# Expert phase: the stores of the expert result rows move from the sync queue to the GpSimd queue

A Trainium2 kernel in raw Bass, reviewed for correctness before it was run.

## The reference

~~~python
import numpy as np
import jax
import jax.numpy as jnp
def _softmax(x, axis=-1):
    return jax.nn.softmax(x, axis=axis)
def _gelu(x):
    return jax.nn.gelu(x, approximate=True)
def _silu(x):
    return jax.nn.silu(x)
def _sigmoid(x):
    return jax.nn.sigmoid(x)
def _layernorm(x, axis=-1, eps=1e-05):
    m = jnp.mean(x, axis=axis, keepdims=True)
    v = jnp.var(x, axis=axis, keepdims=True)
    return (x - m) / jnp.sqrt(v + eps)
def _scatter_add(tgt, idx, src, axis=0):
    return tgt.at[idx].add(src)
def _segment_sum(src, seg, n):
    return jax.ops.segment_sum(src, seg, n)
kernel_name = 'mk_gps_d1_gnn_r8_54e721'
def setup_inputs(seed: int=0):
    np.random.seed(seed)
    _w = jnp.asarray
    def _rec_inputs():
        import jax
        import jax.numpy as jnp
        _gk = jax.random.key(seed)
        x = -8.776e-05 + 1 * jax.random.normal(jax.random.fold_in(_gk, 1), (6250, 256), jnp.float32)
        src = jax.random.randint(jax.random.fold_in(_gk, 2), (100000,), 0, 6250, jnp.int32)
        dst = jax.random.randint(jax.random.fold_in(_gk, 3), (100000,), 0, 6250, jnp.int32)
        _o = jnp.argsort(dst, stable=True)
        src = src[_o]
        dst = dst[_o]
        return (x, src, dst)
    x, src, dst = _rec_inputs()
    def _L0_gnn_setup():
        import jax, jax.numpy as jnp
        import numpy as np
        N = 2500
        E = 40000
        HID = 256
        H = 4
        D = HID // H
        FF = 4 * HID
        def _layernorm(x, g, b, eps=1e-05):
            mu = jnp.mean(x, axis=-1, keepdims=True)
            var = jnp.var(x, axis=-1, keepdims=True)
            return (x - mu) * jax.lax.rsqrt(var + eps) * g + b
        def _transformer_conv(x, edge_index, Wq, bq, Wk, bk, Wv, bv, Wskip, bskip):
            src, dst = (edge_index[0], edge_index[1])
            n = x.shape[0]
            q = (x @ Wq + bq).reshape(n, H, D)
            k = (x @ Wk + bk).reshape(n, H, D)
            v = (x @ Wv + bv).reshape(n, H, D)
            qi = q[dst]
            kj = k[src]
            vj = v[src]
            alpha = jnp.sum(qi * kj, axis=-1) / jnp.sqrt(jnp.float32(D))
            m = jax.ops.segment_max(alpha, dst, num_segments=n)
            ex = jnp.exp(alpha - m[dst])
            denom = jax.ops.segment_sum(ex, dst, num_segments=n)
            a = ex / (denom[dst] + 1e-16)
            out = jax.ops.segment_sum(a[..., None] * vj, dst, num_segments=n)
            out = out.reshape(n, H * D)
            return out + x @ Wskip + bskip
        key = jax.random.key(seed)
        ks = jax.random.split(key, 20)
        w = lambda i, sh: jax.random.normal(ks[i], sh, dtype=jnp.float32) * 0.02
        return {'x': jax.random.normal(ks[0], (N, HID), dtype=jnp.float32), 'edge_index': jax.random.randint(ks[1], (2, E), 0, N, dtype=jnp.int64), 'Wq': w(2, (HID, HID)), 'bq': jnp.zeros((HID,), jnp.float32), 'Wk': w(3, (HID, HID)), 'bk': jnp.zeros((HID,), jnp.float32), 'Wv': w(4, (HID, HID)), 'bv': jnp.zeros((HID,), jnp.float32), 'Wskip': w(5, (HID, HID)), 'bskip': jnp.zeros((HID,), jnp.float32), 'ln1_g': jnp.ones((HID,), jnp.float32), 'ln1_b': jnp.zeros((HID,), jnp.float32), 'W1': w(6, (HID, FF)), 'b1': jnp.zeros((FF,), jnp.float32), 'W2': w(7, (FF, HID)), 'b2': jnp.zeros((HID,), jnp.float32), 'ln2_g': jnp.ones((HID,), jnp.float32), 'ln2_b': jnp.zeros((HID,), jnp.float32)}
    _L0_gnn_all = _L0_gnn_setup()
    _L0_gnn_in = {k: v for k, v in _L0_gnn_all.items() if k in ('Wq', 'bq', 'Wk', 'bk', 'Wv', 'bv', 'Wskip', 'bskip', 'ln1_g', 'ln1_b', 'W1', 'b1', 'W2', 'b2', 'ln2_g', 'ln2_b')}
    del _L0_gnn_all
    def _L0_mix_setup():
        import jax, jax.numpy as jnp
        import numpy as np
        HEADS = 8
        DIM_HEAD = 32
        SCALE = DIM_HEAD ** (-0.5)
        EPS = 1e-05
        def _layernorm_gamma(x, gamma):
            mu = jnp.mean(x, axis=-1, keepdims=True)
            var = jnp.var(x, axis=-1, keepdims=True)
            return (x - mu) * jax.lax.rsqrt(var + EPS) * gamma
        key = jax.random.key(seed)
        k1, k2, k3 = jax.random.split(key, 3)
        B, N, D = (8, 2048, 256)
        hidden = HEADS * DIM_HEAD
        x = jax.random.normal(k1, (B, N, D), dtype=jnp.float32)
        Wqkv = jax.random.normal(k2, (D, 3 * hidden), dtype=jnp.float32) * D ** (-0.5)
        Wout = jax.random.normal(k3, (hidden, D), dtype=jnp.float32) * hidden ** (-0.5)
        gamma = jnp.ones((D,), dtype=jnp.float32)
        return {'x': x, 'Wqkv': Wqkv, 'Wout': Wout, 'gamma': gamma}
    _L0_mix_all = _L0_mix_setup()
    _L0_mix_in = {k: v for k, v in _L0_mix_all.items() if k in ('Wqkv', 'Wout', 'gamma')}
    del _L0_mix_all
    def _L0_ffn_setup():
        import jax, jax.numpy as jnp
        import numpy as np
        NUM_EXPERTS = 8
        TOP_K = 2
        B, S, D = (8, 1024, 256)
        def _moe(tokens, router_w, w1, b1, w2, b2):
            N = tokens.shape[0]
            E = router_w.shape[0]
            logits = tokens.astype(jnp.float32) @ router_w.astype(jnp.float32).T
            probs = jax.nn.softmax(logits, axis=-1)
            rw, re = jax.lax.top_k(probs, TOP_K)
            if TOP_K > 1:
                rw = rw / jnp.maximum(rw.sum(-1, keepdims=True), 1e-12)
            rw = rw.astype(tokens.dtype)
            combine = jnp.zeros((N, E), tokens.dtype).at[jnp.arange(N)[:, None], re].set(rw)
            out = tokens
            for e in range(E):
                h = jax.nn.gelu(tokens @ w1[e] + b1[e], approximate=False)
                y = h @ w2[e] + b2[e]
                out = out + combine[:, e:e + 1] * y
            return out
        key = jax.random.key(seed)
        ks = jax.random.split(key, 4)
        scale = 1.0 / np.sqrt(D).astype(np.float32)
        return {'input_embeddings': jax.random.normal(ks[0], (B, S, D), jnp.float32), 'router_w': jax.random.normal(ks[1], (NUM_EXPERTS, D), jnp.float32) * scale, 'w1': jax.random.normal(ks[2], (NUM_EXPERTS, D, D), jnp.float32) * scale, 'b1': jnp.zeros((NUM_EXPERTS, D), jnp.float32), 'w2': jax.random.normal(ks[3], (NUM_EXPERTS, D, D), jnp.float32) * scale, 'b2': jnp.zeros((NUM_EXPERTS, D), jnp.float32)}
    _L0_ffn_all = _L0_ffn_setup()
    _L0_ffn_in = {k: v for k, v in _L0_ffn_all.items() if k in ('router_w', 'w1', 'b1', 'w2', 'b2')}
    del _L0_ffn_all
    return {'x': x, 'src': src, 'dst': dst, 'L0_gnn_Wq': _L0_gnn_in['Wq'], 'L0_gnn_bq': _L0_gnn_in['bq'], 'L0_gnn_Wk': _L0_gnn_in['Wk'], 'L0_gnn_bk': _L0_gnn_in['bk'], 'L0_gnn_Wv': _L0_gnn_in['Wv'], 'L0_gnn_bv': _L0_gnn_in['bv'], 'L0_gnn_Wskip': _L0_gnn_in['Wskip'], 'L0_gnn_bskip': _L0_gnn_in['bskip'], 'L0_gnn_ln1_g': _L0_gnn_in['ln1_g'], 'L0_gnn_ln1_b': _L0_gnn_in['ln1_b'], 'L0_gnn_W1': _L0_gnn_in['W1'], 'L0_gnn_b1': _L0_gnn_in['b1'], 'L0_gnn_W2': _L0_gnn_in['W2'], 'L0_gnn_b2': _L0_gnn_in['b2'], 'L0_gnn_ln2_g': _L0_gnn_in['ln2_g'], 'L0_gnn_ln2_b': _L0_gnn_in['ln2_b'], 'L0_mix_Wqkv': _L0_mix_in['Wqkv'], 'L0_mix_Wout': _L0_mix_in['Wout'], 'L0_mix_gamma': _L0_mix_in['gamma'], 'L0_ffn_router_w': _L0_ffn_in['router_w'], 'L0_ffn_w1': _L0_ffn_in['w1'], 'L0_ffn_b1': _L0_ffn_in['b1'], 'L0_ffn_w2': _L0_ffn_in['w2'], 'L0_ffn_b2': _L0_ffn_in['b2']}
def reference(x, src, dst, L0_gnn_Wq, L0_gnn_bq, L0_gnn_Wk, L0_gnn_bk, L0_gnn_Wv, L0_gnn_bv, L0_gnn_Wskip, L0_gnn_bskip, L0_gnn_ln1_g, L0_gnn_ln1_b, L0_gnn_W1, L0_gnn_b1, L0_gnn_W2, L0_gnn_b2, L0_gnn_ln2_g, L0_gnn_ln2_b, L0_mix_Wqkv, L0_mix_Wout, L0_mix_gamma, L0_ffn_router_w, L0_ffn_w1, L0_ffn_b1, L0_ffn_w2, L0_ffn_b2):
    import jax
    import jax.numpy as jnp
    def _L0_gnn_ref(x, edge_index, Wq, bq, Wk, bk, Wv, bv, Wskip, bskip, ln1_g, ln1_b, W1, b1, W2, b2, ln2_g, ln2_b):
        import jax, jax.numpy as jnp
        import numpy as np
        N = 2500
        E = 40000
        HID = 256
        H = 4
        D = HID // H
        FF = 4 * HID
        def _layernorm(x, g, b, eps=1e-05):
            mu = jnp.mean(x, axis=-1, keepdims=True)
            var = jnp.var(x, axis=-1, keepdims=True)
            return (x - mu) * jax.lax.rsqrt(var + eps) * g + b
        def _transformer_conv(x, edge_index, Wq, bq, Wk, bk, Wv, bv, Wskip, bskip):
            src, dst = (edge_index[0], edge_index[1])
            n = x.shape[0]
            q = (x @ Wq + bq).reshape(n, H, D)
            k = (x @ Wk + bk).reshape(n, H, D)
            v = (x @ Wv + bv).reshape(n, H, D)
            qi = q[dst]
            kj = k[src]
            vj = v[src]
            alpha = jnp.sum(qi * kj, axis=-1) / jnp.sqrt(jnp.float32(D))
            m = jax.ops.segment_max(alpha, dst, num_segments=n)
            ex = jnp.exp(alpha - m[dst])
            denom = jax.ops.segment_sum(ex, dst, num_segments=n)
            a = ex / (denom[dst] + 1e-16)
            out = jax.ops.segment_sum(a[..., None] * vj, dst, num_segments=n)
            out = out.reshape(n, H * D)
            return out + x @ Wskip + bskip
        x_new = _transformer_conv(x, edge_index, Wq, bq, Wk, bk, Wv, bv, Wskip, bskip)
        h = _layernorm(x + x_new, ln1_g, ln1_b)
        ffn = jax.nn.gelu(h @ W1 + b1, approximate=False) @ W2 + b2
        return _layernorm(h + ffn, ln2_g, ln2_b)
    def _L0_mix_ref(x, Wqkv, Wout, gamma):
        import jax, jax.numpy as jnp
        import numpy as np
        HEADS = 8
        DIM_HEAD = 32
        SCALE = DIM_HEAD ** (-0.5)
        EPS = 1e-05
        def _layernorm_gamma(x, gamma):
            mu = jnp.mean(x, axis=-1, keepdims=True)
            var = jnp.var(x, axis=-1, keepdims=True)
            return (x - mu) * jax.lax.rsqrt(var + EPS) * gamma
        B, N, D = x.shape
        qkv = x @ Wqkv
        q, k, v = jnp.split(qkv, 3, axis=-1)
        def to_heads(t):
            return t.reshape(B, N, HEADS, DIM_HEAD).transpose(0, 2, 1, 3)
        q, k, v = map(to_heads, (q, k, v))
        q = jax.nn.softmax(q, axis=-1) * SCALE
        k = jax.nn.softmax(k, axis=2)
        context = jnp.einsum('bhnd,bhne->bhde', k, v)
        out = jnp.einsum('bhde,bhnd->bhne', context, q)
        out = out.transpose(0, 2, 1, 3).reshape(B, N, HEADS * DIM_HEAD)
        out = out @ Wout
        return _layernorm_gamma(out, gamma)
    def _L0_ffn_ref(input_embeddings, router_w, w1, b1, w2, b2):
        import jax, jax.numpy as jnp
        import numpy as np
        NUM_EXPERTS = 8
        TOP_K = 2
        B, S, D = (8, 1024, 256)
        def _moe(tokens, router_w, w1, b1, w2, b2):
            N = tokens.shape[0]
            E = router_w.shape[0]
            logits = tokens.astype(jnp.float32) @ router_w.astype(jnp.float32).T
            probs = jax.nn.softmax(logits, axis=-1)
            rw, re = jax.lax.top_k(probs, TOP_K)
            if TOP_K > 1:
                rw = rw / jnp.maximum(rw.sum(-1, keepdims=True), 1e-12)
            rw = rw.astype(tokens.dtype)
            combine = jnp.zeros((N, E), tokens.dtype).at[jnp.arange(N)[:, None], re].set(rw)
            out = tokens
            for e in range(E):
                h = jax.nn.gelu(tokens @ w1[e] + b1[e], approximate=False)
                y = h @ w2[e] + b2[e]
                out = out + combine[:, e:e + 1] * y
            return out
        b, s, d = input_embeddings.shape
        tokens = input_embeddings.reshape(b * s, d)
        return _moe(tokens, router_w, w1, b1, w2, b2).reshape(b, s, d)
    edge_index = jnp.stack([src, dst])
    xn = _layernorm(x, axis=-1)
    x = x + _L0_gnn_ref(xn, edge_index, L0_gnn_Wq, L0_gnn_bq, L0_gnn_Wk, L0_gnn_bk, L0_gnn_Wv, L0_gnn_bv, L0_gnn_Wskip, L0_gnn_bskip, L0_gnn_ln1_g, L0_gnn_ln1_b, L0_gnn_W1, L0_gnn_b1, L0_gnn_W2, L0_gnn_b2, L0_gnn_ln2_g, L0_gnn_ln2_b) + _L0_mix_ref(xn[None], L0_mix_Wqkv, L0_mix_Wout, L0_mix_gamma)[0]
    x = x + _L0_ffn_ref(_layernorm(x, axis=-1)[None], L0_ffn_router_w, L0_ffn_w1, L0_ffn_b1, L0_ffn_w2, L0_ffn_b2)[0]
    return x
_drawn_inputs = setup_inputs
def setup_inputs(seed=0):
    import zlib
    import numpy as np
    out = dict(_drawn_inputs(seed))
    spreads = {'L0_gnn_bq': (0.0, 0.8),
     'L0_gnn_bk': (0.0, 0.8),
     'L0_gnn_bv': (0.0, 0.1),
     'L0_gnn_bskip': (0.0, 0.1),
     'L0_gnn_ln1_g': (1.0, 0.2),
     'L0_gnn_ln1_b': (0.0, 0.1),
     'L0_gnn_b1': (0.0, 0.365),
     'L0_gnn_b2': (0.0, 0.1),
     'L0_gnn_ln2_g': (1.0, 0.2),
     'L0_gnn_ln2_b': (0.0, 0.1),
     'L0_mix_gamma': (1.0, 0.2),
     'L0_ffn_b1': (0.0, 0.494),
     'L0_ffn_b2': (0.0, 0.339)}
    factors = {'L0_gnn_Wq': 7.232, 'L0_gnn_Wk': 6.975}
    for name, (base, spread) in spreads.items():
        noise = np.random.default_rng([zlib.crc32(name.encode()), seed]).standard_normal(out[name].shape)
        drawn = base * np.exp(spread * noise) if base else spread * noise
        out[name] = jnp.asarray(drawn.astype(out[name].dtype))
    for name, factor in factors.items():
        out[name] = (out[name] * factor).astype(out[name].dtype)
    return out
~~~

## The kernel before

This version passed the check below.

Parts that the change does not touch are left out, as marked.

~~~python
import concourse.bass as bass
from concourse import mybir
from contextlib import ExitStack
F32 = mybir.dt.float32
BF16 = mybir.dt.bfloat16
I32 = mybir.dt.int32
U32 = mybir.dt.uint32
ALU = mybir.AluOpType
ACT = mybir.ActivationFunctionType
AX = mybir.AxisListType.X
N, D = 6250, 256
E = 100000
P = 125
NT = N // P
EG = 2 * P
NG = E // EG
H, HD = 4, D // 4
MH, MD = 8, D // 8
FF = 4 * D
NE = 8
KC = D // 128
NF = FF // 128
NGR = NT // 2
NSMALL = 8
CAP = N + P
ETILES = 2 * N // P + NE
SPARE = NE
GC = 4
GP = NG // GC
SPC = 8
NCH = 57
NSTEP = NCH * SPC
T = 2 * SPC
R = H * T
VH = HD + 1
SLOT = H * VH
RING = 3
NEG = -float(2 ** 100)
EPS = 1e-5
# ... lines 40 to 57 left out
def constants(nc, c, used):
    with ExitStack() as ctx:
        s_set = nc.alloc_semaphore("const_set")
# ... lines 61 to 75 left out
class Consts:
    def __init__(self, ctx, nc):
        def sb(name, shape, dt=F32):
            return ctx.enter_context(nc.sbuf_tensor(name, shape, dt))
# ... lines 80 to 99 left out
def node_phase(nc, c, used, x, w, kv_d, s1_d, qm_d):
    with ExitStack() as ctx:
        def sb(name, shape, dt=F32):
            return ctx.enter_context(nc.sbuf_tensor("n_" + name, shape, dt))
        def ps(name, shape=(128, 512)):
            return ctx.enter_context(nc.psum_tensor("n_" + name, list(shape), F32))
        def sem(name):
            used.append(nc.alloc_semaphore("n_" + name))
# ... lines 108 to 428 left out
class Chunk:
# ... lines 430 to 434 left out
    def within(self, low, high):
        return not isinstance(self.c, int) or low <= self.c < high
    def place(self, s):
        return (self.off * SPC + s) % RING
    def step(self, s):
# ... lines 440 to 449 left out
class Steps:
    def __init__(self, ctx, nc):
        def sb(name, shape, dt=F32):
            return ctx.enter_context(nc.sbuf_tensor("e_" + name, shape, dt))
# ... lines 454 to 459 left out
def step_tables(nc, c, st, src, dst):
    with ExitStack() as ctx:
        def sb(name, shape, dt=F32):
            return ctx.enter_context(nc.sbuf_tensor("t_" + name, shape, dt))
        def sem(name):
            return ctx.enter_context(nc.semaphore("t_" + name))
# ... lines 466 to 478 left out
        ps = [ctx.enter_context(nc.psum_tensor(f"t_ps{k}", [128, 512], F32)) for k in range(8)]
# ... lines 480 to 562 left out
def edge_phase(nc, c, st, kv_d):
    with ExitStack() as ctx:
        def sb(name, shape, dt=F32):
            return ctx.enter_context(nc.sbuf_tensor("e_" + name, shape, dt))
        def ps(name):
            return ctx.enter_context(nc.psum_tensor("e_" + name, [128, 512], F32))
        def sem(name):
            return ctx.enter_context(nc.semaphore("e_" + name))
# ... lines 571 to 610 left out
        S = {n: sem(n) for n in names}
        block = ctx.enter_context(nc.Block())
        @block.gpsimd
        def _(pool):
            def gather(k):
                for s in range(SPC):
# ... lines 617 to 621 left out
                    else:
                        wait(pool, S["weighted"], free)
                    pool.sem_inc(S["gather_go"], 1)
                    for j in range(2):
                        pool.indirect_dma_start(
# ... lines 627 to 761 left out
        def _(act):
            def weight(k, s):
                q = k.c * SPC + s
                act.wait_ge(S["ex"], k.c + 1)
                wait(act, S["summed"], q - RING + 1)
                w4 = wv[:, k.place(s), :, :].rearrange("p j (h v) -> p j h v", h=H)
                for j in range(2):
                    for h in range(H):
# ... lines 770 to 818 left out
        def _(pe):
# ... lines 820 to 834 left out
            def sum_step(k, s):
# ... lines 836 to 838 left out
                for j in range(2):
                    m = pe.matmul(pa[s % 2][0:P, 0:SLOT], oh[:, k.ring, s, j, :], wv[:, k.place(s), j, :],
                                  start=j == 0, stop=j == 1)
                m.then_inc(S["summed"], 1)
            idR = c.ident[0:R, 0:R]
            def softmax_stage(k, s):
                if s == 1:
# ... lines 846 to 848 left out
                    wait(pe, S["marksT"], k.c)
                    pe.sem_inc(S["turn_go"], 1)
                    pe.transpose(scoreT, masked[:, :, :].rearrange("p h t -> p (h t)"), c.ident[0:P, 0:P])
                    for f in range(2):
# ... lines 853 to 855 left out
                if s == 3:
                    pe.wait_ge(S["fwd_own"], k.c + 1)
                    pe.wait_ge(S["marksT"], k.c + 1)
                    pe.sem_inc(S["turn_go"], 1)
                    for a, col in enumerate((fwd[:, P - 1:P], mark_sum[:, 0:1], mark_sum[:, 1:2])):
                        m = pe.transpose(pR[:, a * R:(a + 1) * R], col, idR)
                    m.then_inc(S["ends"], 1)
                if s == 4:
                    pe.wait_ge(S["fwd_rows"], 3 * k.c + 3)
                    pe.sem_inc(S["turn_go"], 1)
                    pe.transpose(cinT[0], before[:, 0, :, :].rearrange("p h t -> p (h t)"), c.ident[0:1, 0:1]).then_inc(S["fwd_carry"], 1)
                if s == 5:
                    pe.wait_ge(S["bwd_own"], k.c + 1)
                    pe.sem_inc(S["turn_go"], 1)
                    pe.transpose(pR[:, 3 * R:4 * R], bwd[:, 0:1], idR).then_inc(S["starts"], 1)
                if s == 6:
                    pe.wait_ge(S["bwd_rows"], 3 * k.c + 3)
                    pe.sem_inc(S["turn_go"], 1)
                    pe.transpose(cinT[1], before[:, 1, :, :].rearrange("p h t -> p (h t)"), c.ident[0:1, 0:1]).then_inc(S["bwd_carry"], 1)
                if s == 7:
                    pe.wait_ge(S["shifted"], k.c + 1)
                    wait(pe, S["fixarg"], k.c)
                    pe.sem_inc(S["turn_go"], 1)
                    pe.transpose(pR[:, 4 * R:5 * R], bwd[:, 0:1], idR).then_inc(S["maxrow"], 1)
            def exp_back(k):
                pe.wait_ge(S["exped"], k.c + 1)
                wait(pe, S["ex"], k.c)
                pe.sem_inc(S["turn_go"], 1)
                pe.transpose(exT, seg[:, :], idR).then_inc(S["exT"], 1)
            def body(k):
# ... lines 886 to 907 left out
class Routed:
    def __init__(self, ctx, nc):
        def sb(name, shape, dt=F32):
            return ctx.enter_context(nc.sbuf_tensor("x_" + name, shape, dt))
# ... lines 912 to 914 left out
        self.choice = sb("choice", [P, NGR, 2, 2])
        self.place = sb("place", [P, NGR, 2, 2])
        self.result = sb("result", [P, NGR, 4], I32)
        self.placed = sb("placed", [P, NE])
        self.part = sb("part", [P, NE])
        self.zeros = sb("zeros", [P, D])
        self.loaded = ctx.enter_context(nc.semaphore("x_weights_in"))
        self.tok_d = nc.dram_tensor("token_rows", (NE * CAP + SPARE * P, D), F32, kind="Internal").ap()
        self.y_d = nc.dram_tensor("expert_rows", (ETILES * P, D), F32, kind="Internal").ap()
        self.base_d = nc.dram_tensor("base_rows", (N, D), F32, kind="Internal").ap()
def dense_phase(nc, c, xp, w, s1_d, qm_d):
    with ExitStack() as ctx:
        def sb(name, shape, dt=F32):
            return ctx.enter_context(nc.sbuf_tensor("d_" + name, shape, dt))
        def ps(name):
            return ctx.enter_context(nc.psum_tensor("d_" + name, [128, 512], F32))
        def sem(name):
            return ctx.enter_context(nc.semaphore("d_" + name))
# ... lines 933 to 945 left out
        HIDDEN, MIX, FED, TOKEN = range(4)
# ... lines 947 to 966 left out
        names = ("set", "h", "h_link", "tok_link", "route_link", "hb", "mixn", "mixx", "r2", "mix_link", "tok", "base", "logit_shift",
                 "logit_exp", "qT_psum", "qT", "hT_psum", "hT", "tokT_psum", "tokT", "mixed", "ffn", "hidden", "gelu",
                 "logits", "wrT_psum", "wrT", "hits", "ranked", "place", "place_link", "go")
        S = {n: sem(n) for n in names}
        s_var = [sem(f"var{k}") for k in range(4)]
# ... lines 972 to 978 left out
        def _(sp):
            def load(g):
                for dst, src, s, used, count in ((s1, s1_d, s_s1, "h", g.i - 1), (qm, qm_d, s_qm, "qT_psum", g.i - 1),
                                                 (xt, w["x"], s_x, "mixx", 2 * (g.i - 1))):
                    wait(sp, S[used], count)
                    sp.dma_start(dst[:, g.b, :, :],
                                 src[ds(g.i * (2 * P), 2 * P), :].rearrange("(t p) d -> p t d", p=P)).then_inc(s[g.b], 16)
            def store(g):
                sp.wait_ge(S["base"], g.i + 1)
                sp.dma_start(xp.base_d[ds(g.i * (2 * P), 2 * P), :].rearrange("(t p) d -> p t d", p=P),
# ... lines 989 to 1004 left out
            def body(g):
                if g.within(0, NGR - 2):
                    load(g.plus(2))
                if g.within(1, NGR + 1):
                    store(g.plus(-1))
            group_bodies(sp, body, 2, 5)
            for b in range(2):
                sp.wait_ge(s_base[b], 16 * ((NGR + 1 - b) // 2))
        @block.gpsimd
        def _(pool):
# ... lines 1015 to 1034 left out
            def body(g):
# ... lines 1036 to 1058 left out
                if old:
                    m = g.plus(-2)
                    pool.wait_ge(S["place"], m.i + 1)
                    pool.sem_inc(S["go"], 1)
                    for k in range(2):
                        for t in range(2):
# ... lines 1065 to 1074 left out
        def _(dve):
# ... lines 1076 to 1090 left out
            HL, TL, RL, PL = 7, 6, 10, 3
# ... lines 1092 to 1155 left out
            def route_2(g):
# ... lines 1157 to 1174 left out
                dve.tensor_copy(xp.choice[:, ds(g.i, 1), :, :].rearrange("p a k t -> p (a k) t"),
                                topi[:, :, 0:2].rearrange("p t k -> p k t"))
                wait(dve, S["place"], g.i)
                for k in range(2):
                    for t in range(2):
# ... lines 1180 to 1189 left out
            def places(g):
# ... lines 1191 to 1203 left out
                dve.tensor_copy(idx[:, g.b, :], placef[:, :, :].rearrange("p k t -> p (k t)"))
                dve.tensor_copy(xp.place[:, ds(g.i, 1), :, :].rearrange("p a k t -> p (a k) t"), placef[:, :, :]
                                ).then_inc(S["place"], 1)
            def body(g):
                here, nxt, prv, old = g.within(0, NGR), g.within(-1, NGR - 1), g.within(1, NGR + 1), g.within(2, NGR + 2)
# ... lines 1209 to 1216 left out
                if prv:
                    tokens_3(g.plus(-1))
                if here:
                    mix_1(g)
                if old:
                    places(g.plus(-2))
                if here:
                    mix_2(g)
                if prv:
                    route(g.plus(-1))
                    route_2(g.plus(-1))
            dve.wait_ge(S["wrT_psum"], 1)
            dve.tensor_copy(wrT[:, :, :], pl[:, 0:KC * NE].rearrange("p (c e) -> p c e", c=KC)).then_inc(S["wrT"], 1)
            dve.wait_ge(S["set"], 4)
            dve.tensor_copy(xp.placed[:, :], xp.part[:, :])
            dve.memset(xp.zeros[:, :], 0.0)
            dve.wait_ge(s_c, 16 * NSMALL)
            hidden_1(Group(0, 0))
            hidden_2(Group(0, 0))
            group_bodies(dve, body, 2, 5)
        @block.scalar
        def _(act):
            act.wait_ge(s_c, 16 * NSMALL)
            def turned(g, src, dst, psum, made, used):
                act.wait_ge(S[psum], g.i + 1)
                wait(act, S[used], g.i)
                act.activation(dst, src[:, 0:4 * P].rearrange("p (c n) -> p c n", c=KC), ACT.Copy).then_inc(S[made], 1)
            def body(g):
                here, prv = g.within(0, NGR), g.within(1, NGR + 1)
                if here:
                    turned(g, pT[0], qT[:, :, :], "qT_psum", "qT", "mixed")
                    turned(g, pT[1], hT[:, :, :], "hT_psum", "hT", "ffn")
                    for f in range(NF):
                        act.wait_ge(S["hidden"], g.i * NF + f + 1)
                        act.activation(fT[:, f, :], ph[f % 2][:, 0:2 * P], ACT.Gelu, bias=bf1[:, f:f + 1]
                                       ).then_inc(S["gelu"], 1)
                if prv:
                    m = g.plus(-1)
                    turned(m, pT[0], tokT[:, :, :], "tokT_psum", "tokT", "logits")
                    act.wait_ge(S["logit_shift"], m.i + 1)
                    act.activation(pr[:, :, :], pr[:, :, :], ACT.Exp).then_inc(S["logit_exp"], 1)
            group_bodies(act, body, 1, 5)
        @block.tensor
        def _(pe):
            pe.wait_ge(s_c, 16 * NSMALL)
            for cc in range(KC):
                t = pe.transpose(pl[:, cc * NE:(cc + 1) * NE], wr[:, cc * 128:(cc + 1) * 128], c.ident[0:NE, 0:NE])
            t.then_inc(S["wrT_psum"], 1)
            pe.wait_ge(s_w, 16 * 2)
            pe.wait_ge(S["wrT"], 1)
            pe.wait_ge(S["set"], 5)
            def turn(dst, src, made):
                for cc in range(KC):
                    for t in range(2):
                        x = pe.transpose(dst[:, (cc * 2 + t) * P:(cc * 2 + t + 1) * P],
                                         src[:, t, cc * 128:(cc + 1) * 128], c.ident[0:P, 0:P])
                x.then_inc(S[made], 1)
            def ranks(g):
                pe.wait_ge(S["hits"], g.i + 1)
                wait(pe, S["place"], g.i)
                o = [pk[0:P, k * NE:(k + 1) * NE] for k in range(3)]
                pe.matmul(o[0], earlier[:, :], hits[:, 0, :], start=True, stop=True)
                pe.matmul(o[1], ones[:, :], hits[:, 0, :], start=True, stop=False)
                pe.matmul(o[1], earlier[:, :], hits[:, 1, :], start=False, stop=True)
                pe.matmul(o[2], ones[:, :], hits[:, 0, :], start=True, stop=False)
                pe.matmul(o[2], ones[:, :], hits[:, 1, :], start=False, stop=True).then_inc(S["ranked"], 1)
            def down(g, t):
                for f in range(NF):
                    x = pe.matmul(pffn[0:P, t * D:(t + 1) * D], fT[:, f, t * P:(t + 1) * P], W2[:, f, :],
                                  start=f == 0, stop=f == NF - 1)
                return x
            def body(g):
                here, prv, old = g.within(0, NGR), g.within(1, NGR + 1), g.within(2, NGR + 2)
                m = g.plus(-1)
                if here:
                    pe.wait_ge(s_qm[g.b], 16 * g.turn + 16)
                    wait(pe, S["tokT"], g.i - 1)
                    turn(pT[0], qm[:, g.b, :, :], "qT_psum")
                    pe.wait_ge(S["h"], g.i + 1)
                    turn(pT[1], h[:, g.b, :, :], "hT_psum")
                    pe.wait_ge(S["qT"], g.i + 1)
                    wait(pe, S["mixn"], g.i)
                    for t in range(2):
                        for cc in range(KC):
                            x = pe.matmul(pmix[0:P, t * D:(t + 1) * D], qT[:, cc, t * P:(t + 1) * P], c.mixmat[:, cc, :],
                                          start=cc == 0, stop=cc == KC - 1)
                    x.then_inc(S["mixed"], 1)
                if old:
                    ranks(g.plus(-2))
                if here:
                    pe.wait_ge(S["hT"], g.i + 1)
                    for f in range(NF):
                        wait(pe, S["gelu"], g.i * NF + f - 1)
                        for cc in range(KC):
                            x = pe.matmul(ph[f % 2][:, 0:2 * P], W1[:, cc, f * 128:(f + 1) * 128], hT[:, cc, :],
                                          start=cc == 0, stop=cc == KC - 1)
                        x.then_inc(S["hidden"], 1)
                if prv:
                    pe.wait_ge(S["tok"], m.i + 1)
                    turn(pT[0], tok[:, m.b, :, :], "tokT_psum")
                if here:
                    pe.wait_ge(S["gelu"], (g.i + 1) * NF)
                    wait(pe, S["r2"], g.i)
                    down(g, 0)
                if prv:
                    pe.wait_ge(S["tokT"], m.i + 1)
                    for t in range(2):
                        for cc in range(KC):
                            x = pe.matmul(pl[0:P, t * NE:(t + 1) * NE], tokT[:, cc, t * P:(t + 1) * P],
                                          wrT[:, cc, :], start=cc == 0, stop=cc == KC - 1)
                    x.then_inc(S["logits"], 1)
                if here:
                    down(g, 1).then_inc(S["ffn"], 1)
            group_bodies(pe, body, 2, 5)
class Tile:
    def __init__(self, k, off):
        self.k, self.off, self.i = k, off, 4 * k + off
    def plus(self, n):
        return Tile(self.k, self.off + n)
    def place(self, ring):
        return self.off % ring
    def turn(self, ring):
        return 4 // ring * self.k + self.off // ring
    def within(self, low, high):
        return not isinstance(self.i, int) or low <= self.i < high
def tile_bodies(eng, body, extra=0):
    for i in range(4):
        body(Tile(0, i))
    with eng.Fori(1, ETILES // 4 - 1) as k:
        for u in range(4):
            body(Tile(k, u))
    for i in range(4 + extra):
        body(Tile(ETILES // 4 - 1, i))
def expert_phase(nc, c, xp):
    with ExitStack() as ctx:
        def sb(name, shape, dt=F32):
            return ctx.enter_context(nc.sbuf_tensor("m_" + name, shape, dt))
        def sem(name):
            return ctx.enter_context(nc.semaphore("m_" + name))
        reach = sb("reach", [P, NE, NT])
        more = sb("more", [P, NE, NT])
        left = sb("left", [P, NE])
        tiles = sb("tiles", [P, NE])
        ends = sb("ends", [P, NE])
        zero = sb("zero", [P, NE])
        moved = sb("moved", [P, NE])
        chosen = sb("chosen", [P, NGR * 4, NE])
        shift = sb("shift", [P, NGR * 4])
        number = sb("number", [1, ETILES])
        past = sb("past", [1, ETILES, NE])
        skipped = sb("skipped", [1, ETILES, NE])
        which = sb("which", [1, ETILES])
        start = sb("start", [1, ETILES])
        before = sb("before", [1, ETILES])
        whichi, rowi, tail = sb("whichi", [1, ETILES], I32), sb("rowi", [1, ETILES], I32), sb("tail", [1, NE], I32)
        tk = sb("tk", [P, 4, D])
        tkT = sb("tkT", [128, 2, KC, P])
        hid = sb("hid", [P, 2, D])
        hidT = sb("hidT", [128, 2, KC, P])
        y = sb("y", [P, 2, D])
        pt, pu, pt2, py = ([ctx.enter_context(nc.psum_tensor(f"m_{n}{b}", [128, 512], F32)) for b in range(2)]
                           for n in ("pt", "pu", "pt2", "py"))
        s_in = [sem(f"tokens_in{b}") for b in range(4)]
        s_out = [sem(f"y_out{b}") for b in range(2)]
        names = ("iota", "link", "tables", "zeroed", "tkT_psum", "tkT", "up", "biased", "gelu", "hidT_psum", "hidT",
                 "down", "y")
        S = {n: sem(n) for n in names}
        block = ctx.enter_context(nc.Block())
        @block.gpsimd
        def _(pool):
            pool.iota(reach[:, :, :], pattern=[[0, NE], [P, NT]], base=0, channel_multiplier=0,
                      allow_small_or_imprecise_dtypes=True).then_inc(S["iota"], 1)
            pool.iota(number[:, :], pattern=[[1, ETILES]], base=0, channel_multiplier=0,
                      allow_small_or_imprecise_dtypes=True).then_inc(S["iota"], 1)
        @block.sync
        def _(sp):
            for k in range(SPARE):
                sp.dma_start(xp.tok_d[NE * CAP + k * P:NE * CAP + (k + 1) * P, :], xp.zeros[:, :]).then_inc(S["zeroed"], 16)
            sp.wait_ge(S["tables"], 1)
            for e in range(NE):
                row = sp.value_load(tail[0:1, e:e + 1], min_val=e * CAP, max_val=e * CAP + N)
                sp.dma_start(xp.tok_d[ds(row, P), :], xp.zeros[:, :]).then_inc(S["zeroed"], 16)
            sp.wait_ge(S["zeroed"], 16 * (SPARE + NE))
            def load(t):
                row = sp.value_load(rowi[0:1, ds(t.i, 1)], min_val=0, max_val=NE * CAP + (SPARE - 1) * P)
                wait(sp, S["tkT_psum"], t.i - 3)
                sp.dma_start(tk[:, t.place(4), :], xp.tok_d[ds(row, P), :]).then_inc(s_in[t.place(4)], 16)
            def store(t):
                sp.wait_ge(S["y"], t.i + 1)
                sp.dma_start(xp.y_d[ds(t.i * P, P), :], y[:, t.place(2), :]).then_inc(s_out[t.place(2)], 16)
            for i in range(3):
                load(Tile(0, i))
            def body(t):
                if t.within(0, ETILES - 3):
                    load(t.plus(3))
                store(t)
            tile_bodies(sp, body)
            for b in range(2):
                sp.wait_ge(s_out[b], 16 * (ETILES // 2))
        @block.vector
        def _(dve):
            cnt = Count(dve, S["link"])
            cnt.mark(dve.memset(zero[:, :], 0.0))
            cnt.mark(dve.tensor_copy(tail[:, :], xp.placed[0:1, :]))
            cnt.chain(dve.tensor_tensor(left[:, :], xp.placed[:, :], xp.part[:, :], ALU.subtract))
            dve.wait_ge(S["iota"], 2)
            cnt.chain(dve.tensor_tensor(more[:, :, :], left[:, :].unsqueeze(2).broadcast_to([P, NE, NT]),
                                        reach[:, :, :], ALU.is_gt))
            cnt.chain(dve.tensor_reduce(tiles[:, :], more[:, :, :], AX, ALU.add))
            cnt.chain(dve.tensor_tensor_scan(ends[:, :], tiles[:, :], zero[:, :], 0.0, ALU.add, ALU.max))
            cnt.chain(dve.tensor_tensor(past[:, :, :], number[:, :].unsqueeze(2).broadcast_to([1, ETILES, NE]),
                                        ends[0:1, :].unsqueeze(1).broadcast_to([1, ETILES, NE]), ALU.is_ge))
            cnt.mark(dve.tensor_reduce(which[:, :], past[:, :, :], AX, ALU.add))
            cnt.chain(dve.tensor_tensor(skipped[:, :, :], past[:, :, :],
                                        tiles[0:1, :].unsqueeze(1).broadcast_to([1, ETILES, NE]), ALU.mult))
            cnt.chain(dve.tensor_reduce(before[:, :], skipped[:, :, :], AX, ALU.add))
            cnt.chain(dve.tensor_tensor(before[:, :], number[:, :], before[:, :], ALU.subtract))
            cnt.chain(dve.tensor_scalar(start[:, :], which[:, :], float(CAP), None, ALU.mult))
            cnt.chain(dve.scalar_tensor_tensor(start[:, :], before[:, :], float(P), start[:, :], ALU.mult, ALU.add))
            cnt.mark(dve.tensor_copy(rowi[:, :], start[:, :]))
            cnt.chain(dve.tensor_scalar(which[:, :], which[:, :], float(NE - 1), None, ALU.min))
            dve.tensor_copy(whichi[:, :], which[:, :]).then_inc(S["tables"], 1)
            cnt.chain(dve.tensor_tensor(moved[:, :], ends[:, :], tiles[:, :], ALU.subtract))
            cnt.chain(dve.scalar_tensor_tensor(moved[:, :], moved[:, :], float(P), xp.part[:, :],
                                               ALU.mult, ALU.subtract))
            cnt.chain(dve.tensor_tensor(
                chosen[:, :, :], xp.choice[:, :, :, :].rearrange("p g k t -> p (g k t)").unsqueeze(2).broadcast_to([P, NGR * 4, NE]),
                c.iota[0:P, 0:NE].unsqueeze(1).broadcast_to([P, NGR * 4, NE]), ALU.is_equal))
            cnt.chain(dve.tensor_tensor(chosen[:, :, :], chosen[:, :, :],
                                        moved[:, :].unsqueeze(1).broadcast_to([P, NGR * 4, NE]), ALU.mult))
            cnt.chain(dve.tensor_reduce(shift[:, :], chosen[:, :, :], AX, ALU.add))
            dve.tensor_tensor(xp.result[:, :, :].rearrange("p g k -> p (g k)"), shift[:, :],
                              xp.place[:, :, :, :].rearrange("p g k t -> p (g k t)"), ALU.add)
            dve.wait_ge(S["tables"], 1)
            dve.wait_ge(xp.loaded, 16 * 4 * NE)
            def bias_up(t, e):
                dve.wait_ge(S["up"], t.i + 1)
                wait(dve, S["hidT_psum"], t.i - 1)
                dve.tensor_tensor(hid[:, t.place(2), :], pu[t.place(2)][0:P, 0:D],
                                  xp.be[:, 0, ds(e, 1), :].rearrange("p a d -> p (a d)"), ALU.add).then_inc(S["biased"], 1)
            def keep_hidT(t):
                dve.wait_ge(S["hidT_psum"], t.i + 1)
                wait(dve, S["down"], t.i - 1)
                dve.tensor_copy(hidT[:, t.place(2), :, :],
                                pt2[t.place(2)][:, 0:2 * P].rearrange("p (c n) -> p c n", c=KC)).then_inc(S["hidT"], 1)
            def bias_down(t, e):
                dve.wait_ge(S["down"], t.i + 1)
                if t.within(2, ETILES):
                    dve.wait_ge(s_out[t.place(2)], 16 * t.turn(2))
                dve.tensor_tensor(y[:, t.place(2), :], py[t.place(2)][0:P, 0:D],
                                  xp.be[:, 1, ds(e, 1), :].rearrange("p a d -> p (a d)"), ALU.add).then_inc(S["y"], 1)
            def expert_of(t):
                return dve.value_load(whichi[0:1, ds(t.i, 1)], min_val=0, max_val=NE - 1)
            def body(t):
                if t.within(0, ETILES):
                    bias_up(t, expert_of(t))
                if t.within(1, ETILES + 1):
                    keep_hidT(t.plus(-1))
                if t.within(2, ETILES + 2):
                    bias_down(t.plus(-2), expert_of(t.plus(-2)))
            tile_bodies(dve, body, 2)
        @block.scalar
        def _(act):
            act.wait_ge(xp.loaded, 16 * 4 * NE)
            def body(t):
                if t.within(0, ETILES):
                    act.wait_ge(S["tkT_psum"], t.i + 1)
                    wait(act, S["up"], t.i - 1)
                    act.activation(tkT[:, t.place(2), :, :],
                                   pt[t.place(2)][:, 0:2 * P].rearrange("p (c n) -> p c n", c=KC),
                                   ACT.Copy).then_inc(S["tkT"], 1)
                if t.within(1, ETILES + 1):
                    b = t.plus(-1).place(2)
                    act.wait_ge(S["biased"], t.i)
                    act.activation(hid[:, b, :], hid[:, b, :], ACT.Gelu).then_inc(S["gelu"], 1)
            tile_bodies(act, body, 1)
        @block.tensor
        def _(pe):
            pe.wait_ge(xp.loaded, 16 * 4 * NE)
            pe.wait_ge(S["tables"], 1)
            def turn(t):
                pe.wait_ge(s_in[t.place(4)], 16 * t.turn(4) + 16)
                wait(pe, S["tkT"], t.i - 1)
                for cc in range(KC):
                    x = pe.transpose(pt[t.place(2)][:, cc * P:(cc + 1) * P], tk[:, t.place(4), cc * 128:(cc + 1) * 128],
                                     c.ident[0:P, 0:P])
                x.then_inc(S["tkT_psum"], 1)
            def turn_hidden(t):
                b = t.place(2)
                pe.wait_ge(S["gelu"], t.i + 1)
                wait(pe, S["hidT"], t.i - 1)
                for cc in range(KC):
                    x = pe.transpose(pt2[b][:, cc * P:(cc + 1) * P], hid[:, b, cc * 128:(cc + 1) * 128],
                                     c.ident[0:P, 0:P])
                x.then_inc(S["hidT_psum"], 1)
            def expert_of(t):
                return pe.value_load(whichi[0:1, ds(t.i, 1)], min_val=0, max_val=NE - 1)
            def product(out, lhsT, weights, e, done):
                for cc in range(KC):
                    x = pe.matmul(out, lhsT[:, cc, :], weights[:, ds(e, 1), cc, :].rearrange("p a d -> p (a d)"),
                                  start=cc == 0, stop=cc == KC - 1)
                x.then_inc(done, 1)
            def body(t):
                if t.within(0, ETILES - 1):
                    turn(t.plus(1))
                if t.within(0, ETILES):
                    e = expert_of(t)
                    pe.wait_ge(S["tkT"], t.i + 1)
                    wait(pe, S["biased"], t.i - 1)
                    product(pu[t.place(2)][0:P, 0:D], tkT[:, t.place(2), :, :], xp.We1, e, S["up"])
                if t.within(1, ETILES + 1):
                    turn_hidden(t.plus(-1))
                if t.within(2, ETILES + 2):
                    m = t.plus(-2)
                    e = expert_of(m)
                    pe.wait_ge(S["hidT"], m.i + 1)
                    wait(pe, S["y"], m.i - 1)
                    product(py[m.place(2)][0:P, 0:D], hidT[:, m.place(2), :, :], xp.We2, e, S["down"])
            turn(Tile(0, 0))
            tile_bodies(pe, body, 2)
def combine_phase(nc, c, xp, out):
    with ExitStack() as ctx:
        def sb(name, shape, dt=F32):
            return ctx.enter_context(nc.sbuf_tensor("f_" + name, shape, dt))
        def sem(name):
            return ctx.enter_context(nc.semaphore("f_" + name))
        idx = sb("idx", [P, 2, 4], I32)
        ya = sb("ya", [P, 2, 4, D])
        acc = sb("acc", [P, 2, 2, D])
        s_ya, s_in, s_out = ([sem(f"{n}{b}") for b in range(2)] for n in ("y_in", "base_in", "out"))
        s_idx, s_go, s_one, s_sum = sem("idx"), sem("go"), sem("first_added"), sem("both_added")
        block = ctx.enter_context(nc.Block())
        @block.gpsimd
        def _(pool):
            def body(g):
                wait(pool, s_sum, g.i - 1)
                pool.tensor_copy(idx[:, g.b, :], xp.result[:, ds(g.i, 1), :].rearrange("p a k -> p (a k)")
                                 ).then_inc(s_idx, 1)
                pool.wait_ge(s_idx, g.i + 1)
                pool.sem_inc(s_go, 1)
                for k in range(4):
                    pool.indirect_dma_start(out=ya[:, g.b, k, :], out_offset=None, in_=xp.y_d[:, :],
                                            in_offset=bass.IndirectOffsetOnAxis(ap=idx[:, g.b, k:k + 1], axis=0)
                                            ).then_inc(s_ya[g.b], 16)
            group_bodies(pool, body)
        @block.vector
        def _(dve):
            def body(g):
                dve.wait_ge(s_ya[g.b], 64 * g.turn + 64)
                dve.wait_ge(s_in[g.b], 16 * g.turn + 16)
                for k in range(2):
                    for t in range(2):
                        m = dve.scalar_tensor_tensor(
                            acc[:, g.b, t, :], ya[:, g.b, 2 * k + t, :],
                            xp.share[:, ds(g.i, 1), k, t], acc[:, g.b, t, :], ALU.mult, ALU.add)
                    m.then_inc(s_sum if k else s_one, 1)
                    if k == 0:
                        dve.wait_ge(s_one, g.i + 1)
            group_bodies(dve, body)
        @block.sync
        def _(sp):
            def rows(d, g):
                return d[ds(g.i * (2 * P), 2 * P), :].rearrange("(t p) d -> p t d", p=P)
            def load(g):
                if g.within(2, NGR):
                    sp.wait_ge(s_out[g.b], 16 * g.turn)
                sp.dma_start(acc[:, g.b, :, :], rows(xp.base_d, g)).then_inc(s_in[g.b], 16)
            load(Group(0, 0))
            def body(g):
                if g.within(0, NGR - 1):
                    load(g.plus(1))
                sp.wait_ge(s_sum, g.i + 1)
                sp.dma_start(rows(out, g), acc[:, g.b, :, :]).then_inc(s_out[g.b], 16)
            group_bodies(sp, body)
            for b in range(2):
                sp.wait_ge(s_out[b], 16 * ((NGR + 1 - b) // 2))
_INS = ['x', 'src', 'dst', 'L0_gnn_Wq', 'L0_gnn_bq', 'L0_gnn_Wk', 'L0_gnn_bk', 'L0_gnn_Wv', 'L0_gnn_bv',
        'L0_gnn_Wskip', 'L0_gnn_bskip', 'L0_gnn_ln1_g', 'L0_gnn_ln1_b', 'L0_gnn_W1', 'L0_gnn_b1', 'L0_gnn_W2',
        'L0_gnn_b2', 'L0_gnn_ln2_g', 'L0_gnn_ln2_b', 'L0_mix_Wqkv', 'L0_mix_Wout', 'L0_mix_gamma',
        'L0_ffn_router_w', 'L0_ffn_w1', 'L0_ffn_b1', 'L0_ffn_w2', 'L0_ffn_b2']
def build(nc, w, out):
    kv_d = nc.dram_tensor("kv_rows", (N, 2 * D), F32, kind="Internal").ap()
    s1_d = nc.dram_tensor("skip_rows", (N, D), F32, kind="Internal").ap()
    qm_d = nc.dram_tensor("mixq_rows", (N, D), F32, kind="Internal").ap()
# ... lines 1601 to 1615 left out
def kernel(**inputs):
# ... lines 1617 to 1622 left out
    for name in _INS:
        a = _np.ascontiguousarray(inputs[name])
        arrays[f"in_{name}_dram"] = a
        args[name] = nc.dram_tensor(f"in_{name}_dram", a.shape, _mybir.dt.from_np(a.dtype), kind="ExternalInput").ap()
    out = nc.dram_tensor("out_dram", (N, D), _mybir.dt.float32, kind="ExternalOutput").ap()
# ... lines 1628 to 1631 left out
~~~

## The change

In the expert phase, one sync-engine loop both loaded token tiles and stored result tiles, so each load waited in program order behind the previous tile's result. The change gives the stores a loop of their own on GpSimd, which waits for each `y` tile, issues its DMA to `xp.y_d`, and drains the store semaphores at the end. The sync engine then only prefetches token tiles, held back only by the reuse of the four `tk` slots.

~~~diff
--- before.py
+++ after.py
@@ -1378,17 +1378,24 @@
                            for n in ("pt", "pu", "pt2", "py"))
         s_in = [sem(f"tokens_in{b}") for b in range(4)]
         s_out = [sem(f"y_out{b}") for b in range(2)]
         names = ("iota", "link", "tables", "zeroed", "tkT_psum", "tkT", "up", "biased", "gelu", "hidT_psum", "hidT",
-                 "down", "y")
+                 "down", "y", "go")
         S = {n: sem(n) for n in names}
         block = ctx.enter_context(nc.Block())
         @block.gpsimd
         def _(pool):
             pool.iota(reach[:, :, :], pattern=[[0, NE], [P, NT]], base=0, channel_multiplier=0,
                       allow_small_or_imprecise_dtypes=True).then_inc(S["iota"], 1)
             pool.iota(number[:, :], pattern=[[1, ETILES]], base=0, channel_multiplier=0,
                       allow_small_or_imprecise_dtypes=True).then_inc(S["iota"], 1)
+            def body(t):
+                pool.wait_ge(S["y"], t.i + 1)
+                pool.sem_inc(S["go"], 1)
+                pool.dma_start(xp.y_d[ds(t.i * P, P), :], y[:, t.place(2), :]).then_inc(s_out[t.place(2)], 16)
+            tile_bodies(pool, body)
+            for b in range(2):
+                pool.wait_ge(s_out[b], 16 * (ETILES // 2))
         @block.sync
         def _(sp):
             for k in range(SPARE):
                 sp.dma_start(xp.tok_d[NE * CAP + k * P:NE * CAP + (k + 1) * P, :], xp.zeros[:, :]).then_inc(S["zeroed"], 16)
@@ -1400,20 +1407,14 @@
             def load(t):
                 row = sp.value_load(rowi[0:1, ds(t.i, 1)], min_val=0, max_val=NE * CAP + (SPARE - 1) * P)
                 wait(sp, S["tkT_psum"], t.i - 3)
                 sp.dma_start(tk[:, t.place(4), :], xp.tok_d[ds(row, P), :]).then_inc(s_in[t.place(4)], 16)
-            def store(t):
-                sp.wait_ge(S["y"], t.i + 1)
-                sp.dma_start(xp.y_d[ds(t.i * P, P), :], y[:, t.place(2), :]).then_inc(s_out[t.place(2)], 16)
             for i in range(3):
                 load(Tile(0, i))
             def body(t):
                 if t.within(0, ETILES - 3):
                     load(t.plus(3))
-                store(t)
             tile_bodies(sp, body)
-            for b in range(2):
-                sp.wait_ge(s_out[b], 16 * (ETILES // 2))
         @block.vector
         def _(dve):
             cnt = Count(dve, S["link"])
             cnt.mark(dve.memset(zero[:, :], 0.0))
~~~

## The check

The check is the build for the chip, then a run in the instruction-level simulator with its race detector on. The run must end, and the outputs must be finite and agree with the reference within bounds. The ways it can end:

A. it passes
B. a data race: two accesses to the same memory (SBUF, PSUM or DRAM) that nothing orders, a PSUM bank conflict among them
C. a semaphore race: a wait that different increments can meet, or an increment or clear that is not ordered with a wait and can change what the wait sees
D. deadlock or hang: instructions wait on each other for ever, whether the build finds the cycle, the simulator stops, or the run times out
E. NaN or inf turns up in an output or on the way
F. wrong values: finite, but they differ from the reference by more than the check allows
G. a read of memory that was never written or still holds another tile's data, or an access out of bounds
H. the build refuses the kernel: no space, an operand or instruction that the hardware rules do not allow, or a check of the builder such as low-precision accumulation
I. the chip stops the program with an error

## The review, before the run

The main effect is an order that disappears. Before, `load(t+3)` followed `store(t-1)` on the sync engine, so it also sat behind `y >= t`. Now only `wait(sp, S["tkT_psum"], t.i - 3)` holds a load.

**`tk` (four slots).**
- A load of tile t overwrites the slot of tile t-4. The wait asks for t-3 increments, so tiles 0 to t-4 have been transposed.
- The increment is on the second of two transposes, and PE completes in order. The same form already protects `hid`.
- No slot relied on the lost `y` wait.

**`s_in`.**
- Load t+4 shares its semaphore with load t. It is issued only after `tkT_psum >= t+1`, and PE reaches that count only after passing `16 * t.turn(4) + 16`.
- Two loads never share a semaphore in flight.

**Load counts.**
- `ETILES` is 108. The trips are 4, then k = 1..25 times 4, then 4.
- Three initial loads plus `load(t.plus(3))` for t = 0..104 cover tiles 0 to 107 once each.
- The sync engine now ends without a drain, but PE waits for every load and the sync engine still waits for `zeroed`.

**`y` (two slots).**
- DVE writes a slot and increments `S["y"]` on that instruction. Pool waits `S["y"] >= t.i + 1` before the DMA reads it.
- DVE returns to the slot after `dve.wait_ge(s_out[t.place(2)], 16 * t.turn(2))`, a line the change leaves alone. For tile 2 that is 16; for tile 107 it is 16 * 53.
- For `t.plus(-2)` with a negative offset, floor division and modulo still give the right slot and turn.

**`s_out`.**
- Store t+2 needs `y >= t+3`. DVE raises that only after store t's full count, so two stores never share a semaphore in flight.
- The Trainium skill's page "DMA: Bandwidth & Descriptors" says all 16 engines post on a GpSimd DMA and the full 16 means the data landed. The counting therefore does not change with the queue.
- Each slot has 54 stores, which matches `16 * (ETILES // 2)` = 864.

**`S["go"]`.**
- Pool alone increments it, 108 times, and nothing waits on it. It is allocated like the others, and the dense phase has the same idiom, `pool.sem_inc(S["go"], 1)`, before its DMAs.

**Deadlock.**
- Pool issues two iotas before its first wait on `y`, so DVE's `S["iota"]` wait is met.
- The chain is load, PE, ACT, DVE, store, then DVE two tiles later, with no cycle. The sync engine waits for less than before.

**`y_d` into the combine phase.**
- Pool drains both `s_out` semaphores before its block ends, and the combine gathers that read `y_d` are also issued by Pool.
- SBUF reuse between phases relies on the block boundary, as it did when the sync engine drained.

**Other rings under faster loads.**
- `pt` waits for `tkT >= t-1`, `tkT` for `up`, and `pu` for `biased`.
- `hid` waits for `hidT_psum`, `pt2` for `hidT`, `hidT` for `down`, and `py` for `y`. Each ring of two guards itself, and each PSUM tensor fills its own bank.

**Build rules.**
- The DMA is an fp32 copy between SBUF and DRAM, so GpSimd may issue it. It has 125 rows of 1 KiB and few are in flight.
- A runtime loop on Pool is already used through `group_bodies(pool, body)`, and a register-valued wait appears in the dense phase.

**Numerics.** Unchanged: the same bytes go to the same rows.

The place that deserves the least trust is `pool.dma_start(xp.y_d[ds(t.i * P, P), :], ...)`, a plain GpSimd DMA with a register-held DRAM row. The visible code shows that form only on the sync queue. Its bounds come from the same loop variable, and nothing shown forbids it.

Chances: A 89%, B 3%, C 2%, D 2%, E 0.5%, F 0.5%, G 0.5%, H 2%, I 0.5%.

Forecast: A

## The result

The version passed the check.

## Which parts matter

Each of these was run through the same check:

- the change without its part at lines 1391 to 1391 (from `@block.sync`) of the kernel before: deadlocked ("DeadlockException: Deadlock detected! / simulate(): machine quiescent with 6 timeline(s) still parked — deadlock: /   core 0 I-12706: parked on SemWait { wait: SyncWait { sync_type: semaphore, id: 223, ant_name: Some("m_biased"), wait_mode: sem_ge_reg, wait_value: None, wait_reg: Some("Activation_tmp_12693") }, receive_overhead_ns: 8 }")
- the change without its part at lines 1404 to 1406 (from `def store(t):`) of the kernel before: passed the check

## Why

The change moves 108 stores from one queue to another and keeps both semaphores that tie them to the rest of the phase. It also removes an order, since loads no longer sit behind stores on the sync engine.

**`y` into the store.** DVE raises `S["y"]` on the instruction that writes the slot. Pool runs `pool.wait_ge(S["y"], t.i + 1)` before its DMA reads that slot. Without that wait the DMA could read a slot still being written (not run).

**The store back to DVE.** The store adds 16 to `s_out[t.place(2)]`, and `bias_down` waits on `dve.wait_ge(s_out[t.place(2)], 16 * t.turn(2))` from tile 2 on. The run without the GpSimd part, in which no engine stores any tile, shows that DVE cannot go on without these increments: it deadlocked.

Counting it out, DVE's body for t = 4 (trip k = 1, u = 0) runs `bias_up` for tile 4 and `keep_hidT` for tile 3. It then reaches `bias_down` for tile 2, which needs 16 on `s_out[0]`, and nothing adds it. `bias_up` for tile 5 stands later in DVE's code, in its body for t = 5, so `S["biased"]` stops at 5.

ACT runs ahead to its body for t = 6, where `act.wait_ge(S["biased"], t.i)` needs 6. So ACT waits for DVE, and DVE waits for the missing store. The message agrees, with Activation parked on `m_biased` in a register-valued wait. It prints only that one of the six parked timelines, so DVE's place is read from the code.

**Store counts.** `tile_bodies(pool, body)` covers tiles 0 to 107, which is 54 per slot. The drain waits for `16 * (ETILES // 2)`, or 864, and each slot adds exactly that. Had `store(t)` stayed on the sync engine beside the new loop, each tile would have had two stores, from two queues, on one `s_out` semaphore, where DVE's waits and the drain count one store of 16 per tile (not run).

**`tk` without the old brake.** A load of tile t reuses the slot of tile t-4. `wait(sp, S["tkT_psum"], t.i - 3)` holds it until tiles 0 to t-4 have been transposed. That wait alone protects the slot, and it also keeps two loads of one `s_in` semaphore from being in flight together. Asking for one transpose less would let a load overwrite a tile that PE may still be reading (not run).

**`y_d` into the combine phase.** The drain moved with the stores: Pool waits for both `s_out` semaphores before its block ends.

The other part left out, `def store(t):`, passed. With its call removed, the function is never run, so that result says nothing about ordering.

Not settled: whether `pool.sem_inc(S["go"], 1)` is needed, since no printed line waits on it and no run leaves it out alone. No timing is printed, so nothing shows whether the change is faster.

## On a chip

The Trainium skill's page "DMA: Bandwidth & Descriptors" says all 16 engines post the increment on a GpSimd DMA and that only the full 16 means the data has landed, so the `s_out` waits, which count in sixteens, should carry over to the chip. No chip run is shown, and whether software descriptor generation on GpSimd makes these 108 stores faster or slower than the sync queue is open.

## The review in hindsight

The forecast was right. The deciding step was following the `y` ring in both directions: Pool waits for `S["y"]` before the DMA, and DVE waits for `s_out` before it writes the slot again, with 54 stores per slot against a drain of 864. The deadlock in the run without the GpSimd part confirms that DVE depends on those increments.

The review also asked the right question about the order that the move removes. It showed that `wait(sp, S["tkT_psum"], t.i - 3)` protects `tk` without the old `y` wait. The place it trusted least, a plain GpSimd DMA with a register-held DRAM row, built and ran. No real flaw stands out. Its deadlock paragraph names the chain without counting trips, but the conclusion holds.

## What to carry to other kernels

When a DMA moves to another engine's queue, carry across its wait, its completion increments and its final drain, and remove the old call so that the counts stay the same. Here, leaving out the new stores after the old ones were gone left DVE with no slot to write, and the hang surfaced on ACT, an engine the change does not touch. Then list what the old queue's program order was holding back, and find for each buffer the semaphore wait that still protects it.
